# A change to a kernel

A Trainium2 kernel in raw Bass. Each change is traced through the code before it is run; then its result is given, and at the end why.

## The inputs

From the reference program:

~~~python
kernel_name = 'mk_hybrid_d1_jaxref_r8_64d692'
~~~

The reference program's inputs, by name, type and shape:

~~~text
L0_attn_a_x: float32 [16, 256, 128]
L0_attn_a_wq: float32 [128, 128]
L0_attn_a_bq: float32 [128]
L0_attn_a_wk: float32 [128, 128]
L0_attn_a_bk: float32 [128]
L0_attn_a_wv: float32 [128, 128]
L0_attn_a_bv: float32 [128]
L0_attn_a_wo: float32 [128, 128]
L0_attn_a_bo: float32 [128]
L0_attn_b_W_qkv: float32 [128, 384]
L0_attn_b_b_qkv: float32 [384]
L0_attn_b_W_proj: float32 [128, 128]
L0_attn_b_b_proj: float32 [128]
L0_ffn_Wr: float32 [128, 8]
L0_ffn_Wg: float32 [8, 128, 512]
L0_ffn_Wu: float32 [8, 128, 512]
L0_ffn_Wd: float32 [8, 512, 128]
~~~

## The kernel

This version passes the check below. Parts that the changes do not touch are left out, as marked.

~~~python
from contextlib import ExitStack
import concourse.bass as bass
from concourse import mybir
F32 = mybir.dt.float32
BF16 = mybir.dt.bfloat16
I32 = mybir.dt.int32
ALU = mybir.AluOpType
ACT = mybir.ActivationFunctionType
AX_X = mybir.AxisListType.X
P = 128
B, T, D = 16, 256, 128
H, HD = 16, 8
NBLK = B * T // P
TERMS = 6
ROWS = TERMS * HD
E, HID = 8, 512
# ... lines 17 to 24 left out
NEG = -3.0e38
DEPTH_SCALE = float(12.0 ** -0.5)
PCH = 23
POS = [8 * (h // 8) + 4 * (h % 2) + (h % 8) // 2 for h in range(H)]
RING = 3
RSQRT_MAGIC = float(0x5F3759DF)
def after(eng, sem, value):
    if isinstance(value, int) and value <= 0:
        return
    eng.wait_ge(sem, value)
def fixed(eng, value):
    if not isinstance(value, int):
        eng.compute_val(value)
# ... lines 38 to 40 left out
def build(nc, A, out):
    with ExitStack() as ctx:
        def sb(name, shape, dt=F32):
            return ctx.enter_context(nc.sbuf_tensor(name, shape, dt))
# ... lines 45 to 48 left out
        def dram(name, shape, dt=F32):
            return nc.dram_tensor(name, shape, dt, kind="Internal").ap()
        psS = [psum("psS0"), psum("psS1")]
        psT = [psum("psT0"), psum("psT1")]
        psO = [psum("psO0"), psum("psO1")]
        psM = psum("psM")
        psN = psum("psN")
        x = sb("x", [P, NBLK, D])
        cst = sb("cst", [P, CST_COLS])
        mean_rstd = sb("mean_rstd", [P, NBLK, 2])
# ... lines 59 to 66 stand in the diff
        xT = [sb(f"xT{r}", [P, T]) for r in range(RING)]
        qk = sb("qk", [P, 2, T])
        rest = sb("rest", [P, 2, T])
        part = sb("part", [P, 2, 3, T], BF16)
# ... lines 71 to 78 stand in the diff
        rden = sb("rden", [P, H])
        on = sb("on", [P, D])
        onT = sb("onT", [P, D])
        head_ones = cst[:, CST_HEAD:CST_HEAD + P]
        absq = sb("absq", [P, T])
        junk = sb("junk", [P, 3, T])
        st = sb("st", [P, 4])
        row = sb("row", [1, 56])
        prow = sb("prow", [1, 8, H])
        half = sb("half", [1, 2, H])
# ... lines 89 to 95 left out
        gb = [pT[:].rearrange("p a (b c) -> p (a b) c", c=D), xn[:]]
# ... lines 97 to 124 left out
        scr_part = dram("scr_part", (2, P, TERMS, T), BF16)
        scr_m = dram("scr_m", (2, 8, 2, T), BF16)
# ... lines 127 to 131 left out
        s_const = sem("s_const")
        s_const_dve = sem("s_const_dve")
# ... lines 134 to 143 left out
        r_sem = {n: sem("R_" + n) for n in ["xn", "T_ps", "T", "lg_ps", "lg", "d12", "e12", "pickb", "cnt_ps", "cnt",
                                            "slots", "x"]}
        r_scat = [sem(f"R_scat{g}") for g in range(G)]
        r_gat = [[sem(f"R_gat{g}{q}") for q in range(4)] for g in range(G)]
        f_sem = {n: sem("F_" + n) for n in ["T_ps", "xT", "gu", "silu", "h", "hT_ps", "hTa", "hTb", "y_ps", "y"]}
        f_ld = [sem(f"F_ld{i}") for i in range(2)]
        f_st = [sem(f"F_st{i}") for i in range(2)]
        chain = [0]
        def link(ins):
            chain[0] += 1
# ... lines 154 to 160 stand in the diff
            L = Layer()
            L.tag, L.causal = tag, causal
            L.s = {n: sem(f"{tag}_{n}") for n in SEMS}
            L.w_in = sb(f"w_in{tag}", [P, 4, D])
            L.w_perm = sb(f"w_perm{tag}", [P, 2, D])
            L.b_in = sb(f"b_in{tag}", [1, 4, D])
            L.b_perm = sb(f"b_perm{tag}", [1, 2, D])
            L.b_col = sb(f"b_col{tag}", [P, 2])
            L.pe_hook = L.act_hook = L.dve_hook = L.pool_hook = L.sp_hook = None
            return L
        LA = layer("A", True)
        LB = layer("B", False)
        LB.s["pT"] = LB.s["exp"]
        def kcols(L):
            return 384 if L.causal else 512
# ... lines 176 to 182 stand in the diff
            last.then_inc(s["bcol_ps"], 1)
        def pe_step(pe, L, j, c, P_, V_, S_, T_, O_):
            s = L.s
            bS, bT, bO = j - 2, j - 3, j - 4
            rP, rS, rT, rO = c % 3, (c - 2) % 3, (c - 3) % 3, (c - 4) % 3
            cols = kcols(L)
            def pv_quad(b, r, q):
                after(pe, s["pT"], 16 * b + 4 * q + 4)
                if q % 2 == 0:
                    after(pe, s["oT"], 2 * (b - 1) + q // 2 + 1)
                for kb in range(2):
                    for i in range(4):
                        h = 4 * q + i
                        if kb == 0:
                            dst, src = (0, T), (0, T)
                        elif L.causal:
                            dst, src = (P, T), (T, T + P)
                        else:
                            dst, src = (0, T), (T, 2 * T)
                        o0 = (q % 2) * T
                        last = nc.tensor.matmul(psO[q // 2][32 * i:32 * i + 32, o0 + dst[0]:o0 + dst[1]],
                                                vp[r][:, kb, h, :], pT[:, h % 8, src[0]:src[1]],
                                                start=(kb == 0), stop=(kb == 1), skip_group_check=True)
                last.then_inc(s["PV"], 1)
            def out_transposes(qb):
                for q in range(4):
                    last = nc.tensor.transpose(psN[:, q * P:(q + 1) * P], oT[:, q, qb * P:(qb + 1) * P], ident[:])
                last.then_inc(s["tO_ps"], 1)
            def out_transpose_on(qb):
                after(pe, s["on"], 2 * bO + qb + 1)
                nc.tensor.transpose(psN[:, 0:P], on[:], ident[:]).then_inc(s["onT_ps"], 1)
            def out_project(qb):
                after(pe, s["onT"], 2 * bO + qb + 1)
                nc.tensor.matmul(psN[:, P:2 * P], onT[:], L.w_in[:, 3, :], start=True, stop=False)
                nc.tensor.matmul(psN[:, P:2 * P], ones_row[0:1, 0:P], L.b_in[0:1, 3, :],
# ... lines 218 to 264 stand in the diff
                        pv_quad(bO, rO, 3)
                if h == 1 and S_ and not L.causal:
                    after(pe, s["pool"], PCH * (j - 1))
                    after(pe, s["v"], bS)
                    after(pe, s["row"], 4 * j if P_ else 4 * min(j, B))
                    nc.tensor.matmul(psM[:, 0:2 * H], ones_row[0:1, 0:P],
                                     prow[0:1, 0:2, :].rearrange("p a h -> p (a h)"),
                                     start=True, stop=True, skip_group_check=True)
                    for u in range(2):
                        last = nc.tensor.matmul(psM[0:8, 2 * H + u:2 * H + u + 1],
                                                prow[0:1, 2, 8 * u:8 * u + 8], ones_row[0:1, 0:1],
                                                start=False, stop=True, skip_group_check=True)
                    last.then_inc(s["bc_ps"], 1)
                if h == (2 if L.causal else 3) and P_:
                    after(pe, s["xs"], j + 1)
                    if not L.causal:
# ... lines 281 to 286 left out
                    for k in range(2):
                        last = nc.tensor.transpose(psM[:, k * P:(k + 1) * P], xs[:, k, :], ident[:])
                    last.then_inc(s["xT_ps"], 1)
                if h == 5 and P_:
                    after(pe, s["xT"], j + 1)
                    for o in range(2):
                        last = nc.tensor.matmul(psM[:, o * T:(o + 1) * T], L.w_perm[:, o, :], xT[rP][:],
                                                start=(o == 0), stop=True, skip_group_check=True)
                    last.then_inc(s["qk_ps"], 1)
                if h == 12 and V_:
                    if not L.causal:
                        after(pe, s["bc"], 2 * (j - 1))
                    after(pe, s["m2"], 2 * bS + 1)
                    if P_:
                        after(pe, s["qk"], 2 * (j + 1))
                    else:
                        after(pe, s["qk"], 2 * B)
                    after(pe, s["v"], bS)
                    for k in range(2):
                        nc.tensor.matmul(psM[:, k * P:(k + 1) * P], xT[rS][:, k * P:(k + 1) * P], L.w_in[:, 2, :],
                                         start=(k == 0), stop=False, skip_group_check=True)
                        last = nc.tensor.matmul(psM[:, k * P:(k + 1) * P], ones_row[0:1, 0:P], L.b_in[0:1, 2, :],
                                                start=False, stop=True, skip_group_check=True)
                    last.then_inc(s["v_ps"], 1)
                if h == 14 and P_ and not L.causal:
                    after(pe, s["col"], 4 * j + 2)
                    after(pe, s["v"], bS + 1)
                    after(pe, s["bc"], 2 * (j - 1))
                    nc.tensor.matmul(psM[:, 0:T], head_ones, absq[:],
                                     start=True, stop=True, skip_group_check=True).then_inc(s["qsum_ps"], 1)
                if h == 15 and P_ and not L.causal:
                    after(pe, s["col"], 4 * j + 4)
                    after(pe, s["qsum"], j + 1)
                    for i in range(4):
                        last = nc.tensor.transpose(psM[0:1, i * P:(i + 1) * P], st[:, i:i + 1], ident[:])
                    last.then_inc(s["row_ps"], 1)
                if h == 4 and O_:
                    after(pe, s["oT"], 2 * bO + 2)
                    if T_:
                        after(pe, s["m2"], 2 * (bT + 1))
                    else:
                        after(pe, s["x1"], 2 * bO)
                    out_transposes(0)
                if h == 6 and O_:
                    out_transpose_on(0)
# ... lines 332 to 338 stand in the diff
                        after(pe, s["bc"], 2 * (j - 1))
                    max_transposes(bS, 0)
                if h == 11 and O_:
                    after(pe, s["x1"], 2 * bO + 1)
                    out_transposes(1)
                if h == 13 and O_:
                    out_transpose_on(1)
                if h == 14 and O_:
                    out_project(1)
                if L.pe_hook and isinstance(j, int):
                    L.pe_hook(pe, j, h)
        def act_setup(act, L):
            act.wait_ge(L.s["bcol_ps"], 1)
            nc.scalar.activation(L.b_col[:], psM[:, 0:2], ACT.Copy).then_inc(L.s["bcol"], 1)
            act.wait_ge(L.s["bcol"], 1)
        def act_step(act, L, j, c, P_, V_, S_, T_, O_):
            s = L.s
            bS, bT, bO = j - 2, j - 3, j - 4
            rP = c % 3
            cols = kcols(L)
            def split_copy(i):
# ... lines 360 to 362 left out
                src = qk if i == 0 else rest
                nc.scalar.activation(part[:, :, i, :], src[:], ACT.Copy).then_inc(s["split"], 1)
            def high_max(b, u, ring):
                after(act, s["mT"], 2 * b + u + 1)
                after(act, s["mscr"], 16 * (2 * b + u))
                if L.causal:
                    nc.scalar.activation(mrow[0:8, 0, :], (psM, psN)[u][0:8, 0:T], ACT.Copy).then_inc(s["m1"], 1)
                else:
                    after(act, s["bc"], 2 * (b + 1))
                    nc.scalar.activation(mrow[0:8, 0, :], (psM, psN)[u][0:8, 0:T], ACT.Identity,
                                         bias=neg_shift[ring][0:8, u:u + 1]).then_inc(s["m1"], 1)
            def evac_oT(b, half):
                after(act, s["PV"], 4 * b + 2 * half + 2)
                after(act, s["tO_ps"], 2 * b)
                nc.scalar.activation(oT[:, 2 * half:2 * half + 2, :], psO[half][:].rearrange("p (a t) -> p a t", a=2),
                                     ACT.Copy).then_inc(s["oT"], 1)
            def evac_onT(qb):
                after(act, s["onT_ps"], 2 * bO + qb + 1)
                after(act, s["y"], 2 * bO + qb)
                nc.scalar.activation(onT[:], psN[:, 0:P], ACT.Copy).then_inc(s["onT"], 1)
            for h in range(H):
                if h == 1 and T_:
                    high_max(bT, 1, (c - 3) % 3)
                if h == 2 and O_:
                    evac_oT(bO, 1)
                if h == (3 if L.causal else 4) and P_:
                    after(act, s["xT_ps"], j + 1)
                    after(act, s["v_ps"], j - 2)
                    nc.scalar.activation(xT[rP][:], psM[:, 0:T], ACT.Copy).then_inc(s["xT"], 1)
                if h in (6, 7) and P_:
                    after(act, s["qk_ps"], j + 1)
                    after(act, s["split"], 4 * j)
                    if not L.causal:
                        after(act, s["col"], 4 * j)
                    for o in (h - 6,):
                        nc.scalar.activation(qk[:, o, :], psM[:, o * T:(o + 1) * T], ACT.Identity,
                                             bias=L.b_col[:, o:o + 1]).then_inc(s["qk"], 1)
                if h == 7 and O_:
                    evac_onT(0)
                if h == 10 and S_:
                    high_max(bS, 0, (c - 2) % 3)
                if h == 14 and O_:
                    evac_onT(1)
                if L.act_hook and isinstance(j, int):
                    L.act_hook(act, j, h)
# ... lines 408 to 420 stand in the diff
                    split_copy(h // 12)
                if h == 8 and P_ and not L.causal:
                    after(act, s["qk"], 2 * j + 2)
                    after(act, s["qsum_ps"], j)
                    nc.scalar.activation(absq[:], qk[:, 0, :], ACT.Abs).then_inc(s["col"], 1)
                if h in (4, 10, 11) and P_ and not L.causal:
                    i = {4: 3, 10: 1, 11: 2}[h]
                    after(act, s["row_ps"], j)
                    after(act, s["col"], 4 * j)
                    src = (qk[:, 0, :], qk[:, 1, :], xT[rP][:])[i - 1]
                    if i == 3:
                        after(act, s["xT"], j + 1)
                    nc.scalar.activation(junk[:, i - 1, :], src, ACT.Square if i == 1 else ACT.Abs,
                                         accum_out=st[:, i:i + 1]).then_inc(s["col"], 1)
                if h == 13 and T_:
                    evac_oT(bT, 0)
# ... lines 437 to 444 left out
        def dve_step(dve, L, j, c, P_, V_, S_, T_, O_):
            s = L.s
            bS, bT, bO = j - 2, j - 3, j - 4
            rS = (c - 2) % 3
            C_ = not L.causal and (not isinstance(j, int) or 0 <= j - 1 < B)
# ... lines 450 to 455 left out
            def low_max(b, u, ring):
                after(dve, s["m1"], 2 * b + u + 1)
                shift = 0.0 if L.causal else neg_shift[ring][0:8, u:u + 1]
                nc.vector.scalar_tensor_tensor(out=mrow[0:8, 1, :], in0=(psM, psN)[u][0:8, 0:T], scalar=shift,
                                               in1=mrow[0:8, 0, :], op0=ALU.add,
                                               op1=ALU.subtract).then_inc(s["m2"], 1)
            def normalise(qb):
                after(dve, s["tO_ps"], 2 * bO + qb + 1)
                after(dve, s["onT_ps"], 2 * bO + qb)
                o4 = psN[:].rearrange("p (h c) -> p h c", c=32)
                nc.vector.reciprocal(rden[:], o4[:, :, HD]).then_inc(s["rden"], 1)
                after(dve, s["rden"], 2 * bO + qb + 1)
                nc.vector.tensor_tensor(out=on[:].rearrange("p (h c) -> p h c", c=HD), in0=o4[:, :, 0:HD],
                                        in1=rden[:].unsqueeze(2).to_broadcast([P, H, HD]),
                                        op=ALU.mult).then_inc(s["on"], 1)
            def residual(qb):
                after(dve, s["y"], 2 * bO + qb + 1)
                blk = x[:, bass.ds(2 * bO + qb, 1), :]
# ... lines 474 to 498 stand in the diff
                        blk = 2 * j + k
                        ins = nc.vector.tensor_scalar(xs[:, k, :].unsqueeze(1), x[:, bass.ds(blk, 1), :],
                                                      mean_rstd[:, bass.ds(blk, 1), 0:1].rearrange("p a b -> p (a b)"),
                                                      mean_rstd[:, bass.ds(blk, 1), 1:2].rearrange("p a b -> p (a b)"),
                                                      ALU.subtract, ALU.mult)
                    ins.then_inc(s["xs"], 1)
                if h == 2 and T_:
                    low_max(bT, 1, (c - 3) % 3)
# ... lines 507 to 510 left out
                if h == 3 and C_:
# ... lines 512 to 515 left out
                    nc.vector.tensor_scalar(prow[0:1, 7, :].bitcast(I32), prow[0:1, 6, :].bitcast(I32), -1.0,
                                            RSQRT_MAGIC, ALU.mult, ALU.add).then_inc(s["seed"], 1)
                if h == 1 and S_ and not L.causal:
                    r = (c - 2) % 3
                    after(dve, s["bc_ps"], j - 1)
                    after(dve, s["exp"], 16 * (j - 5) + 16)
                    nc.vector.tensor_copy(scb[r][:].rearrange("p a h -> p (a h)"),
                                          psM[:, 0:2 * H]).then_inc(s["bc"], 1)
                    nc.vector.tensor_copy(neg_shift[r][:], psM[0:8, 2 * H:2 * H + 2]).then_inc(s["bc"], 1)
                if h == 14 and P_ and not L.causal:
                    after(dve, s["qsum_ps"], j + 1)
                    after(dve, s["row_ps"], j)
                    nc.vector.tensor_reduce(st[:, 0:1], psM[:, 0:T], AX_X, ALU.max).then_inc(s["qsum"], 1)
                if h == 15 and P_ and not L.causal:
                    after(dve, s["row_ps"], j + 1)
                    after(dve, s["pool"], PCH * j)
                    for i, op in enumerate((ALU.max, ALU.add, ALU.max)):
                        for u in range(2):
                            src = psM[0:1, i * P:(i + 1) * P].rearrange("p (a u t i) -> p u a t i", a=2, u=2, i=HD)
                            ins = nc.vector.tensor_reduce(
                                row[0:1, 16 * i + 8 * u:16 * i + 8 * u + 8].rearrange("p (a t) -> p a t", a=2),
                                src[:, u], AX_X, op)
                        ins.then_inc(s["row"], 1)
                    nc.vector.tensor_reduce(row[0:1, 48:49], psM[0:1, 3 * P:4 * P], AX_X,
                                            ALU.max).then_inc(s["row"], 1)
                if h == 11 and P_ and L.causal:
                    split_rest(0)
                if h == 10 and S_:
                    low_max(bS, 0, (c - 2) % 3)
                if h == 13 and V_:
                    after(dve, s["v_ps"], bS + 1)
                    after(dve, s["PV"], 4 * (bS - 2))
                    nc.vector.tensor_copy(vp[rS][:, :, :, 0:HD],
                                          psM[:, 0:T].rearrange("p (k h c) -> p k h c", k=2, c=HD)).then_inc(s["v"], 1)
                if h == 12 and O_:
                    normalise(1)
                if h == 14 and P_ and L.causal:
# ... lines 553 to 557 left out
        def pool_step(pool, L, j, c, P_, V_, S_, T_, O_):
            s = L.s
            bT = j - 3
            if L.pool_hook and isinstance(j, int):
                L.pool_hook(pool, j, 0)
            if not L.causal and (not isinstance(j, int) or 0 <= j - 1 < B):
# ... lines 564 to 566 left out
                m05, p15 = half[0:1, 0, :], half[0:1, 1, :]
                mul, add = ALU.mult, ALU.add
                ops = [(W, fro, inf_x, mul), (V, W, inf_x, mul)]
                ops += [(NC, q_row, q_row, mul), (KK, k_col, k_col, mul), (NC, NC, KK, add), (NC, NC, m05, mul)]
                for it in range(3):
                    src = Y if it == 0 else S2
                    ops += [(W, src, src, mul), (W, W, V, mul), (W, W, m05, mul), (W, W, p15, add), (S2, src, W, mul)]
                ops += [(S2, S2, S2, add), (C, NC, S2, mul)]
# ... lines 575 to 583 left out
            if not L.causal and P_:
                nothing = zero[:, 0:1].unsqueeze(2).to_broadcast([P, 2, T])
                after(pool, s["qk"], 2 * (j + 1))
                after(pool, s["scr_w"], 96 * j)
                for n, (o, a, b_, op) in enumerate(((part[:, :, 0, :], qk[:], nothing, ALU.add),
                                                    (rest[:], qk[:], part[:, :, 0, :], ALU.subtract),
                                                    (part[:, :, 1, :], rest[:], nothing, ALU.add),
                                                    (part[:, :, 2, :], rest[:], part[:, :, 1, :], ALU.subtract))):
                    if n > 0:
                        after(pool, s["split"], 4 * j + n)
                    nc.gpsimd.tensor_tensor(out=o, in0=a, in1=b_, op=op).then_inc(s["split"], 1)
            if not L.causal and isinstance(j, int):
                L.pool_hook(pool, j, H)
            if L.causal and T_:
                fixed(pool, 16 * bT + 1)
                for h in range(H):
                    after(pool, s["exp"], 16 * bT + h + 1)
                    if h < H - 1:
# ... lines 602 to 608 stand in the diff
                        L.pool_hook(pool, j, h + 1)
        def sp_step(sp, L, j, c, P_, V_, S_, T_, O_):
            s = L.s
            bS, bT = j - 2, j - 3
            def max_rows(b, u, r):
                ready, read, written = (fixed(sp, v) for v in (2 * b + u + 1, 32 * (2 * b + u), 16 * (2 * b + u + 1)))
                after(sp, s["m2"], ready)
                after(sp, s["mrow"], read)
                sp.dma_start(scr_m[u], mrow[:]).then_inc(s["mscr"], 16)
                after(sp, s["mscr"], written)
                for par in range(2):
                    sp.dma_start(qst[r][64 * par + ROWS:64 * par + ROWS + 2, 4 * u:4 * u + 4, :],
                                 scr_m[u, 4 * par:4 * par + 4].rearrange("t k q -> k t q")).then_inc(s["mrow"], 16)
# ... lines 622 to 624 left out
            if T_:
                max_rows(bT, 1, (c - 3) % 3)
            beside(0)
            if not isinstance(j, int) or 0 <= j - 1 < B:
# ... lines 629 to 637 left out
                sp.dma_start(scr_part[1, :, 0:3:2, :], k3[:, 0:1, :].to_broadcast([P, 2, T])).then_inc(s["scr_w"], 16)
# ... lines 639 to 641 left out
                after(sp, s["ST"], scored)
                after(sp, s_mset, 2 * RING)
                for o, st in enumerate((qst, kst)):
                    for par in range(2):
                        sp.dma_start(st[r][64 * par:64 * par + ROWS, :, :],
                                     scr_part[o, 64 * par:64 * par + 64].rearrange("(t i) r q -> (i r) t q", t=8)
                                     ).then_inc(s["stack"], 16)
            beside(1)
            if S_:
                max_rows(bS, 0, (c - 2) % 3)
            beside(2)
            beside(3)
# ... lines 654 to 659 stand in the diff
                for d in range(3):
                    step(eng, L, j + d, (7 + d) % 3, True, True, True, True, True)
            for j in range(B, B + 4):
                step(eng, L, j, j % 3, *flags(j))
        def dve_ln_stats(dve, lo, hi, done):
            for k in range(lo, hi):
                ins = nc.vector.bn_stats(bn6[:, k, :], x[:, k, :])
            link(ins)
            for k in range(lo, hi):
                ins = nc.vector.bn_aggr(mean_rstd[:, k, :], bn6[:, k, :])
            link(ins)
            dve_ln_root(lo, hi, done)
        def dve_ln_root(lo, hi, done):
            ve, y, a = (nwt[:, i, lo:hi] for i in range(3))
            link(nc.vector.tensor_scalar(ve, mean_rstd[:, lo:hi, 1], EPS, None, ALU.add))
            rsqrt(ve, y, a)
            nc.vector.tensor_copy(mean_rstd[:, lo:hi, 1], y).then_inc(done, 1)
        def rsqrt(v, y, a):
            link(nc.vector.tensor_scalar(a.bitcast(I32), v.bitcast(I32), 1, None, ALU.logical_shift_right))
            link(nc.vector.tensor_scalar(y.bitcast(I32), a.bitcast(I32), -1.0, RSQRT_MAGIC, ALU.mult, ALU.add))
            for _ in range(3):
                link(nc.vector.scalar_tensor_tensor(out=a, in0=y, scalar=-0.5, in1=y, op0=ALU.mult, op1=ALU.mult))
                link(nc.vector.tensor_tensor(out=a, in0=a, in1=v, op=ALU.mult))
                link(nc.vector.scalar_tensor_tensor(out=y, in0=a, scalar=1.5, in1=y, op0=ALU.add, op1=ALU.mult))
        def tiles_done(p, count):
            return 16 * ((count + 1 - p) // 2)
        def ffn_over(eng, l):
            eng.wait_ge(f_sem["y"], TILES * (l + 1))
            for i in range(2):
                eng.wait_ge(f_st[i], tiles_done(i, TILES * (l + 1)))
        def layer_over(eng, L):
            s = L.s
            for name, count in (("x1", 2 * B), ("y", 2 * B), ("exp", 16 * B), ("PV", 4 * B), ("oT", 2 * B),
                                ("onT", 2 * B), ("stack", 64 * B), ("mrow", 64 * B), ("v", B), ("split", 4 * B),
                                ("pT", 16 * B)):
                eng.wait_ge(s[name], count)
        logit_bank = [psM, psO[0]]
        count_bank = [psM, psO[1]]
        def dve_ln_at(dve, h, lo, done, times):
            if h < 8:
                for k in (lo + 2 * h, lo + 2 * h + 1):
                    ins = nc.vector.bn_stats(bn6[:, k, :], x[:, k, :])
                if h == 7:
                    link(ins)
            elif h < 10:
                for k in range(lo + 8 * (h - 8), lo + 8 * (h - 7)):
                    ins = nc.vector.bn_aggr(mean_rstd[:, k, :], bn6[:, k, :])
                link(ins)
# ... lines 708 to 714 left out
        def pe_tokens(pe, n, i):
            g, r = n % G, r_sem
            pe.wait_ge(r["xn"], GBLK * n + 4 * i + 4)
            if i > 0:
                pe.wait_ge(r["T"], 4 * n + i)
            for m in range(4):
                last = nc.tensor.transpose(psM[:, m * P:(m + 1) * P],
                                           xn[:, g * GBLK + 4 * i + m, :], ident[:])
            last.then_inc(r["T_ps"], 1)
        def pe_logits(pe, n, i):
            g, r = n % G, r_sem
            pe.wait_ge(r["T"], 4 * n + (4 if g == 0 else i + 1))
            for m in range(4):
                k = 4 * i + m
                last = nc.tensor.matmul(logit_bank[g][:, E * k:E * k + E], xnT[i][:, m * P:(m + 1) * P], wr[:],
                                        start=True, stop=True, skip_group_check=True)
            last.then_inc(r["lg_ps"], 1)
        def pe_counts(pe, n):
# ... lines 733 to 735 left out
            ps = count_bank[g]
            nc.tensor.matmul(ps[:, 0:P], triu[:], rhs, start=True, stop=True, skip_group_check=True)
            nc.tensor.matmul(ps[:, P:2 * P], onesb[:], rhs, start=True, stop=True,
                             skip_group_check=True).then_inc(r["cnt_ps"], 1)
# ... lines 740 to 743 left out
        def act_tokens(act, n, i):
# ... lines 745 to 747 left out
            nc.scalar.activation(xnT[i][:], psM[:], ACT.Copy).then_inc(r["T"], 1)
        def act_weights(act, n):
            r = r_sem
            act.wait_ge(r["d12"], n + 1)
            nc.scalar.activation(e1[:], v12[:, 2, :], ACT.Exp).then_inc(r["e12"], 1)
# ... lines 753 to 766 left out
        def dve_route_part(dve, n, stage):
# ... lines 768 to 778 left out
            if stage < 2:
                i = stage
                link(nc.vector.tensor_reduce(v12[:, i, :], lg[:], AX_X, ALU.max))
                link(nc.vector.tensor_tensor(out=ea[:], in0=lg[:], in1=wide(v12[:, i, :]), op=ALU.is_equal))
                link(nc.vector.tensor_tensor(out=ea[:], in0=ea[:], in1=desc, op=ALU.mult))
                link(nc.vector.tensor_reduce(slotf[:, 0, :], ea[:], AX_X, ALU.max))
                link(nc.vector.tensor_tensor(out=pick[i][:], in0=desc, in1=wide(slotf[:, 0, :]), op=ALU.is_equal))
            if stage == 0:
                link(nc.vector.scalar_tensor_tensor(out=lg[:], in0=pick[0][:], scalar=-1e38, in1=lg[:],
                                                    op0=ALU.mult, op1=ALU.add))
            if stage == 1:
                nc.vector.tensor_tensor(out=v12[:, 2, :], in0=v12[:, 1, :], in1=v12[:, 0, :],
                                        op=ALU.subtract).then_inc(r["d12"], 1)
                nc.vector.tensor_tensor(out=pickb[:], in0=pick[0][:], in1=pick[1][:],
                                        op=ALU.add).then_inc(r["pickb"], 1)
            if stage == 2:
                dve.wait_ge(r["e12"], n + 1)
                link(nc.vector.tensor_scalar(slotf[:, 0, :], e1[:], 1.0, None, ALU.add))
# ... lines 797 to 803 left out
            if stage == 3:
                link(nc.vector.tensor_copy(ea[:], cnt))
                for sh in (1, 2, 4, 8):
                    nc.vector.tensor_copy(b[:, 0:sh, :], a[:, 0:sh, :])
                    link(nc.vector.tensor_tensor(out=b[:, sh:, :], in0=a[:, sh:, :], in1=a[:, :GBLK - sh, :], op=ALU.add))
                    a, b = b, a
            if stage == 4:
                link(nc.vector.tensor_scalar(pc[:, 0, :], a[:, GBLK - 1, :], float(P - 1), None, ALU.add))
# ... lines 812 to 814 left out
            if stage == 5:
                link(nc.vector.tensor_copy(pc[:, 0, :], pci[:, 0, :]))
                c, d = 0, 1
                for sh in (1, 2, 4):
                    nc.vector.tensor_copy(pc[:, d, 0:sh], pc[:, c, 0:sh])
                    link(nc.vector.tensor_tensor(out=pc[:, d, sh:], in0=pc[:, c, sh:], in1=pc[:, c, :E - sh], op=ALU.add))
                    c, d = d, (2 if d == 1 else 1)
                link(nc.vector.tensor_tensor(out=pc[:, 3, :], in0=end, in1=pc[:, 0, :], op=ALU.subtract))
            if stage == 6:
                link(nc.vector.tensor_tensor(out=b[:], in0=a[:], in1=cnt, op=ALU.subtract))
                link(nc.vector.tensor_tensor(out=a[:], in0=b[:], in1=pre, op=ALU.add))
                link(nc.vector.tensor_tensor(out=b[:], in0=a[:], in1=pc[:, 3, :].unsqueeze(1).to_broadcast(shape),
                                             op=ALU.add))
                for i in range(2):
                    link(nc.vector.tensor_tensor(out=a[:], in0=b[:], in1=pick[i][:], op=ALU.mult))
                    link(nc.vector.tensor_reduce(slotf[:, i, :], a[:], AX_X, ALU.add))
            if stage == 7:
# ... lines 832 to 834 left out
                link(nc.vector.tensor_reduce(tef[:], cmpt[:], AX_X, ALU.add))
# ... lines 836 to 860 left out
        def dve_add_expert(n, k, i):
            blk = x[:, bass.ds(k, 1), :]
            w = wgt[0][:, i, bass.ds(k, 1)]
            nc.vector.scalar_tensor_tensor(out=blk, in0=gb[0][:, bass.ds(2 * k + i, 1), :], scalar=w,
                                           in1=blk, op0=ALU.mult, op1=ALU.add).then_inc(r_sem["x"], 1)
# ... lines 866 to 870 left out
        def dve_combine_1(dve, n, q):
            dve.wait_ge(r_gat[1][q], 16 * 8 * (n // G + 1))
            for i in range(2):
                for k in range(4 * q, 4 * q + 4):
                    blk = x[:, GBLK + k, :]
                    nc.vector.scalar_tensor_tensor(out=blk, in0=gb[1][:, 2 * k + i, :], scalar=wgt[1][:, i, k:k + 1],
                                                   in1=blk, op0=ALU.mult, op1=ALU.add).then_inc(r_sem["x"], 1)
                dve.wait_ge(r_sem["x"], 2 * GBLK * n + 8 * q + 4 * (i + 1))
        def tile_loop(step, eng, l, second=None, window=None, between=None, last=None):
            start = TILES - 2 - GBLK
            for k in range(4):
                step(eng, l, k, k % 2)
            for lo, hi in ((4, NT - 3), (NT - 3, start), (start, TILES - 2)):
# ... lines 884 to 887 left out
                with eng.Fori(lo, hi - 3, 4) as k:
                    for d in range(4):
                        step(eng, l, k + d, d % 2)
                        if lo == start and between is not None:
                            between(eng, l, k + d - start)
            for k in range(TILES - 2, TILES + 2):
                step(eng, l, k, k % 2)
                if last is not None:
                    last(eng, l, k - TILES + 2)
        def live(k, d):
            return not isinstance(k, int) or 0 <= k + d < TILES
        def pe_tile(pe, l, k, p):
            f, n0 = f_sem, l * TILES
            def tokens(t, p):
                after(pe, f_ld[p], 8 * (n0 + t - p) + 16)
                after(pe, f["xT"], n0 + t)
                nc.tensor.transpose(psM[:, 0:P], xin[p][:], ident[:]).then_inc(f["T_ps"], 1)
            if isinstance(k, int) and k == 0:
                tokens(0, 0)
            if live(k, 0):
# ... lines 908 to 911 left out
                nc.tensor.matmul(psS[p][:], xTt[p][:], wg[:, bass.ds(e, HID)], start=True, stop=True)
                nc.tensor.matmul(psT[p][:], xTt[p][:], wu[:, bass.ds(e, HID)],
# ... lines 914 to 916 left out
            if live(k, -1):
                after(pe, f["h"], n0 + k)
                for half_, done in ((0, "hTa"), (1, "hTb")):
                    after(pe, f[done], n0 + k - 1)
                    for m in range(2):
                        hb = 2 * half_ + m
                        last = nc.tensor.transpose(psO[half_][:, m * P:(m + 1) * P],
                                                   hh[1 - p][:, hb * P:(hb + 1) * P], ident[:])
                    last.then_inc(f["hT_ps"], 1)
            if live(k, -2):
# ... lines 927 to 930 left out
                for hb in range(HB):
                    last = nc.tensor.matmul(psN[:, 0:P], hT[p][:, hb, :], wd[:, bass.ds(e + hb * P, P)],
                                            start=(hb == 0), stop=(hb == HB - 1))
                last.then_inc(f["y_ps"], 1)
        def act_tile(act, l, k, p):
            f, n0 = f_sem, l * TILES
            def tokens(t, p):
                after(act, f["T_ps"], n0 + t + 1)
                after(act, f["gu"], n0 + t - 1)
                nc.scalar.activation(xTt[p][:], psM[:, 0:P], ACT.Copy).then_inc(f["xT"], 1)
# ... lines 941 to 944 left out
            if live(k, 0):
                after(act, f["gu"], n0 + k + 1)
                after(act, f["h"], n0 + k - 1)
                nc.scalar.activation(sg[p][:], psS[p][:], ACT.Silu).then_inc(f["silu"], 1)
# ... lines 949 to 953 left out
        def dve_tile(dve, l, k, p):
# ... lines 955 to 960 left out
            if live(k, 0):
                after(dve, f["silu"], n0 + k + 1)
                after(dve, f["hT_ps"], 2 * (n0 + k - 1))
                nc.vector.tensor_tensor(out=hh[p][:], in0=sg[p][:], in1=psT[p][:], op=ALU.mult).then_inc(f["h"], 1)
            if live(k, -2):
                after(dve, f["y_ps"], n0 + k - 1)
                after(dve, f_st[p], 8 * (n0 + k - 2 - p))
                nc.vector.tensor_copy(ysb[p][:], psN[:, 0:P]).then_inc(f["y"], 1)
# ... lines 969 to 1022 left out
        def sp_beside(sp, j, point):
            experts = slice(2 * point, 2 * point + 2)
# ... lines 1025 to 1046 left out
        def pe_beside(l):
            L, n = (LA, LB)[l], 2 * l
            def hook(pe, j, h):
                if j == 1 and h == 15:
                    pe.wait_ge(L.s["w_vo"], 64)
                if j == 17 and 2 <= h < 6:
                    if h == 2:
                        pe.wait_ge(s_wffn, 16 * 17)
                        pe.wait_ge(s_half, 4)
                        pe.wait_ge(L.s["v"], B - 1)
                        if l == 1:
                            pe.wait_ge(L.s["bc"], 2 * B)
# ... lines 1059 to 1064 left out
                if j == 17 and h == 11:
                    pe.wait_ge(L.s["m2"], 2 * B - 1)
                    pe_counts(pe, n)
                    pe.wait_ge(r_sem["cnt"], n + 1)
                if j == 19 and h in (0, 2, 4):
                    if h == 0:
                        pe.wait_ge(L.s["v"], B)
                    pe_tokens(pe, n + 1, h // 2)
                if j == 19 and h in (3, 6, 9):
                    if h == 3:
                        pe.wait_ge(L.s["oT"], 2 * B - 1)
# ... lines 1076 to 1091 left out
        def dve_beside(l):
            n = 2 * l
            def hook(dve, j, h):
# ... lines 1095 to 1100 left out
                if l == 0 and j == 1 and h == 15:
                    dve.wait_ge(s_mset, 2 * RING)
                    nc.vector.memset(half[0:1, 0, :], -0.5).then_inc(s_half, 1)
                    nc.vector.memset(half[0:1, 1, :], 1.5).then_inc(s_half, 1)
# ... lines 1105 to 1138 left out
        for l, L in enumerate((LA, LB)):
# ... lines 1140 to 1154 left out
            pipeline(sp_step, sp, LB)
            sp_ffn(sp, 1)
            sp.wait_ge(r_sem["x"], 2 * GBLK * 3)
            sp.dma_start(out_dram[:, 0:GBLK, :], x[:, 0:GBLK, :]).then_inc(s_out, 16)
            for q in range(4):
                lo = GBLK + 4 * q
                sp.wait_ge(r_sem["x"], 2 * GBLK * 3 + 8 * (q + 1))
                sp.dma_start(out_dram[:, lo:lo + 4, :], x[:, lo:lo + 4, :]).then_inc(s_out, 16)
            sp.wait_ge(s_out, 16 * 5)
# ... lines 1164 to 1175 stand in the diff
                    nc.gpsimd.memset(zero[:], 0.0).then_inc(s_zero, 1)
                ins = nc.gpsimd.memset(kst[r][:], -1.0)
            for r in range(RING):
                nc.gpsimd.memset(vp[r][:], 0.0).then_inc(s_mset, 1)
            pool.wait_ge(s_mset, RING)
            for r in range(RING):
                nc.gpsimd.memset(vp[r][:, :, :, HD:HD + 1], 1.0).then_inc(s_mset, 1)
            pipeline(pool_step, pool, LA)
            pool_scatter(pool, 0, range(17, 2 * GBLK))
# ... lines 1185 to 1199 left out
                tile_loop(act_tile, act, l)
                if l == 0:
                    ffn_over(act, 0)
                    act.wait_ge(r_sem["x"], 2 * GBLK)
                    pipeline(act_step, act, LB)
        @block.vector
        def _(dve):
            nc.vector.memset(ones_row[:], 1.0).then_inc(s_const_dve, 1)
            dve.wait_ge(s_xin, 16)
# ... lines 1209 to 1215 stand in the diff
                layer_over(dve, (LA, LB)[l])
                n = 2 * l + 1
                dve_ln_stats(dve, NBLK - 4, NBLK, s_ln[n])
                dve.wait_ge(s_ln[n], 2)
                dve_tokens(dve, n, NBLK - 4, NBLK)
                dve_route(dve, n)
                def gathered():
                    for q in range(4):
                        dve.wait_ge(r_gat[0][q], 16 * 8 * (l + 1))
                tile_loop(dve_tile, dve, l, window=gathered, between=dve_combine_0,
                          last=dve_ln_tail if l == 0 else None)
# ... lines 1227 to 1231 left out
        def _(pe):
            pe.wait_ge(s_const, 5)
# ... lines 1234 to 1270 left out
    shape, dtype = _OUTS[0]
# ... lines 1272 to 1275 left out
~~~

## The check

Each version is built for the chip and then run in the instruction-level simulator with its race detector on. The run must end, and the outputs must be finite and agree with the reference within bounds. A version can fail by a data race, a semaphore race, a deadlock, NaN or inf, wrong values, a read of memory that it has not written, or a refusal by the build. The simulator fills memory that was never written with NaN and refuses most reads of bytes that still belong to an earlier tile.

## Change 1, to the kernel above

~~~diff
--- before.py
+++ after.py
@@ -59,8 +59,8 @@
         bn6 = sb("bn6", [P, NBLK, 6])
         nwt = sb("nwt", [P, 3, NBLK])
         ident = sb("ident", [P, P])
-        identb = sb("identb", [P, P], BF16)
-        trib = sb("trib", [P, P], BF16)
+        tri = sb("tri", [P, T])
+        masked = sb("masked", [P, 2, 3 * P], BF16)
         tick = sb("tick", [1, 2])
         ones_row = sb("ones_row", [1, T])
         xs = sb("xs", [P, 2, D])
@@ -71,8 +71,7 @@
         qst = [sb(f"qst{r}", [P, 8, T], BF16) for r in range(RING)]
         kst = [sb(f"kst{r}", [P, 8, T], BF16) for r in range(RING)]
         vp = [sb(f"vp{r}", [P, 2, H, 32]) for r in range(RING)]
-        mx3 = sb("mx3", [P, 2, 3, 8])
-        mxu = sb("mxu", [P, 2, 2, 8])
+        mx3 = sb("mx3", [P, 2, 2, 8])
         mrow = sb("mrow", [8, 2, T], BF16)
         pT = sb("pT", [P, 8, 512])
         oT = sb("oT", [P, 4, T])
@@ -154,7 +153,7 @@
             ins.then_inc(s_chain, 1)
             nc.vector.wait_ge(s_chain, chain[0])
         SEMS = ["w", "w_vo", "wp", "bcol_ps", "bcol", "xs", "xT_ps", "xT", "qk_ps", "qk", "split", "scr_w", "stack",
-                "S", "mx", "mxu", "mT", "m1", "m2", "mscr", "mrow", "ST", "exp", "pT", "PV", "oT", "tO_ps",
+                "S", "mx", "mT", "m1", "m2", "mscr", "mrow", "ST", "exp", "pT", "PV", "oT", "tO_ps",
                 "rden", "on", "onT_ps", "onT", "y", "x1", "v_ps", "v",
                 "col", "qsum_ps", "qsum", "row_ps", "row", "pool", "bc_ps", "bc", "seed"]
         def layer(tag, causal):
@@ -176,7 +175,7 @@
         def pe_setup(pe, L):
             s = L.s
             pe.wait_ge(s["wp"], 4)
-            pe.wait_ge(s_const_dve, 2)
+            pe.wait_ge(s_const_dve, 1)
             for o in range(2):
                 last = nc.tensor.matmul(psM[:, o:o + 1], L.b_perm[0:1, o, :], ones_row[0:1, 0:1],
                                         start=(o == 0), stop=True, skip_group_check=True)
@@ -218,47 +217,46 @@
                                  start=False, stop=True).then_inc(s["y"], 1)
             def max_transposes(b, u):
                 for qb in range(2):
-                    src = mxu if L.causal else mx3
-                    last = nc.tensor.transpose((psM, psN)[u][0:8, qb * P:(qb + 1) * P], src[:, u, qb, :], ident[:])
+                    last = nc.tensor.transpose((psM, psN)[u][0:8, qb * P:(qb + 1) * P], mx3[:, u, qb, :], ident[:])
                 last.then_inc(s["mT"], 1)
             for h in range(H):
                 par, t = h % 2, h // 2
                 r64 = slice(64 * par, 64 * par + ROWS)
-                m64 = slice(64 * par, 64 * par + ROWS + 2)
+                m64 = slice(64 * (1 - par), 64 * (1 - par) + ROWS + 2)
+                def scores(half):
+                    ps, q_, k_ = psS[par], qst[rS], kst[rS]
+                    q0 = slice(half * P, half * P + P)
+                    n = P if L.causal and half == 0 else T
+                    c0 = (P if L.causal else T) * half
+                    return nc.tensor.matmul(ps[:, c0:c0 + n], q_[r64, t, q0], k_[r64, t, 0:n],
+                                            start=(half == 0), stop=True, skip_group_check=True)
+                def scores_t(half):
+                    ps, q_, k_ = psT[1 - par], qst[rT], kst[rT]
+                    q0 = P if L.causal and half == 1 else 0
+                    c0 = T * half
+                    return nc.tensor.matmul(ps[:, c0:c0 + T - q0], k_[m64, t, half * P:half * P + P], q_[m64, t, q0:T],
+                                            start=True, stop=True, skip_group_check=True)
                 if S_:
                     if h == 0:
                         after(pe, s["stack"], 64 * (bS + 1))
                     after(pe, s["mx"], 16 * bS + h - 1)
-                    ps, q_, k_ = psS[h % 2], qst[rS], kst[rS]
-                    if L.causal:
-                        for c0, k in ((0, 0), (P, 1)):
-                            nc.tensor.matmul(ps[:, c0:c0 + P], q_[r64, t, k * P:(k + 1) * P],
-                                             k_[r64, t, k * P:(k + 1) * P],
-                                             start=True, stop=False, skip_group_check=True)
-                            nc.tensor.matmul(ps[:, c0:c0 + P], identb[:], trib[:],
-                                             start=False, stop=True, skip_group_check=True)
-                        nc.tensor.matmul(ps[:, 2 * P:3 * P], q_[r64, t, P:T], k_[r64, t, 0:P],
-                                         start=True, stop=True, skip_group_check=True).then_inc(s["S"], 1)
-                    else:
-                        nc.tensor.matmul(ps[:, 0:T], q_[r64, t, 0:P], k_[r64, t, :],
-                                         start=True, stop=True, skip_group_check=True)
-                        nc.tensor.matmul(ps[:, T:2 * T], q_[r64, t, P:T], k_[r64, t, :],
-                                         start=True, stop=True, skip_group_check=True).then_inc(s["S"], 1)
+                    last_s = scores(0)
                 if T_:
                     if h % 8 == 0:
                         after(pe, s["mrow"], 32 * (2 * bT + h // 8 + 1))
                     after(pe, s["exp"], 16 * bT + h - 1)
-                    ps, q_, k_ = psT[h % 2], qst[rT], kst[rT]
-                    nc.tensor.matmul(ps[:, 0:T], k_[m64, t, 0:P], q_[m64, t, :],
-                                     start=True, stop=True, skip_group_check=True)
-                    q0 = P if L.causal else 0
-                    nc.tensor.matmul(ps[:, T:cols], k_[m64, t, P:T], q_[m64, t, q0:T],
-                                     start=True, stop=True, skip_group_check=True).then_inc(s["ST"], 1)
+                    last_t = scores_t(0)
+                if S_:
+                    last_s = scores(1)
+                    last_s.then_inc(s["S"], 1)
+                if T_:
+                    last_t = scores_t(1)
+                    last_t.then_inc(s["ST"], 1)
                 if T_ and h in (5, 9, 13):
                     pv_quad(bT, rT, (h - 5) // 4)
                 if h == 1:
                     if T_:
-                        after(pe, s["mxu"] if L.causal else s["mx"], (2 if L.causal else 16) * (bT + 1))
+                        after(pe, s["mx"], 16 * (bT + 1))
                         after(pe, s["x1"], 2 * bO)
                         max_transposes(bT, 1)
                     if O_:
@@ -332,7 +330,7 @@
                 if h == 8 and O_:
                     out_project(0)
                 if h == 9 and S_:
-                    after(pe, s["mxu"] if L.causal else s["mx"], 2 * bS + 1 if L.causal else 16 * bS + 8)
+                    after(pe, s["mx"], 16 * bS + 8)
                     after(pe, s["qk"], 2 * (j + 1) if P_ else 2 * B)
                     after(pe, s["v"], bS)
                     if not L.causal:
@@ -408,13 +406,14 @@
                 if T_:
                     after(act, s["ST"], 16 * bT + h + 1)
                     after(act, s["PV"], 4 * bT + h // 4 - 1)
+                    g = h ^ 1
                     if L.causal:
-                        nc.scalar.activation(pT[:, h % 8, 0:cols], psT[h % 2][:, 0:cols], ACT.Exp,
+                        nc.scalar.activation(pT[:, g % 8, 0:cols], psT[g % 2][:, 0:cols], ACT.Exp,
                                              scale=float(HD) ** -0.5).then_inc(s["exp"], 1)
                     else:
-                        i = POS[h]
+                        i = POS[g]
                         r = (c - 3) % 3
-                        nc.scalar.activation(pT[:, h % 8, 0:cols], psT[h % 2][:, 0:cols], ACT.Exp,
+                        nc.scalar.activation(pT[:, g % 8, 0:cols], psT[g % 2][:, 0:cols], ACT.Exp,
                                              scale=scb[r][:, 0, i:i + 1],
                                              bias=scb[r][:, 1, i:i + 1]).then_inc(s["exp"], 1)
                 if h in (9, 12) and P_ and L.causal:
@@ -474,25 +473,24 @@
                 nc.vector.tensor_tensor(out=blk, in0=blk, in1=psN[:, P:2 * P].unsqueeze(1),
                                         op=ALU.add).then_inc(s["x1"], 1)
             for h in range(H):
-                if L.causal and ((h == 8 and S_) or (h == 0 and T_)):
-                    b, u = (bS, 0) if h == 8 else (bT, 1)
-                    after(dve, s["mx"], 16 * b + 8 * u + 8)
-                    after(dve, s["mT"], 2 * b + u - 1)
-                    nc.vector.tensor_tensor(out=mxu[:, u], in0=mx3[:, u, 0:2, :], in1=mx3[:, u, 0:3:2, :],
-                                            op=ALU.max).then_inc(s["mxu"], 1)
                 if S_:
                     u = h // 8
                     pos = (h % 2) * 4 + (h % 8) // 2
                     after(dve, s["S"], 16 * bS + h + 1)
                     if h % 8 == 0:
-                        if L.causal:
-                            after(dve, s["mxu"], 2 * bS + u - 1)
-                        else:
-                            after(dve, s["mT"], 2 * bS + u - 1)
-                    n = 3 if L.causal else 2
-                    nc.vector.tensor_reduce(mx3[:, u, 0:n, pos:pos + 1].rearrange("p a b -> p (a b)"),
-                                            psS[h % 2][:, 0:kcols(L)].rearrange("p (a k) -> p a k", a=n),
-                                            AX_X, ALU.max).then_inc(s["mx"], 1)
+                        after(dve, s["mT"], 2 * bS + u - 1)
+                    if L.causal:
+                        after(dve, s["mx"], 16 * bS + h - 1)
+                        for qb, cols in ((0, slice(0, P)), (1, slice(P, 3 * P))):
+                            n = cols.stop - cols.start
+                            ins = nc.vector.tensor_tensor_reduce(
+                                out=masked[:, h % 2, cols], in0=psS[h % 2][:, cols], in1=tri[:, T - n:T], scale=1.0, scalar=NEG,
+                                op0=ALU.add, op1=ALU.max, accum_out=mx3[:, u, qb, pos:pos + 1])
+                    else:
+                        ins = nc.vector.tensor_reduce(mx3[:, u, :, pos:pos + 1].rearrange("p a b -> p (a b)"),
+                                                      psS[h % 2][:].rearrange("p (a k) -> p a k", a=2),
+                                                      AX_X, ALU.max)
+                    ins.then_inc(s["mx"], 1)
                 if h == 0 and P_:
                     after(dve, s["xT_ps"], j)
                     for k in range(2):
@@ -602,7 +600,7 @@
                         fixed(pool, 16 * bT + h + 2)
                     else:
                         nc.gpsimd.tensor_tensor(out=tick[:, 0:1], in0=tick[:, 1:2], in1=tick[:, 1:2], op=ALU.add)
-                    d = pT[:, h % 8, 0:384].rearrange("p (a k) -> p a k", a=3)[:, 0:3:2, :]
+                    d = pT[:, (h ^ 1) % 8, 0:384].rearrange("p (a k) -> p a k", a=3)[:, 0:3:2, :]
                     nc.gpsimd.affine_select(out=d, in_=d, compare_op=ALU.is_ge, fill=0.0, base=0,
                                             pattern=[[0, 2], [1, P]], channel_multiplier=-1).then_inc(s["pT"], 1)
                     if L.pool_hook and isinstance(j, int):
@@ -654,6 +652,10 @@
         def pipeline(step, eng, L):
             def flags(j):
                 return [0 <= j < B] + [0 <= j - d < B for d in (2, 2, 3, 4)]
+            if L.causal:
+                for j in range(B + 4):
+                    step(eng, L, j, j % 3, *flags(j))
+                return
             for j in range(7):
                 step(eng, L, j, j % 3, *flags(j))
             with eng.Fori(7, B - 2, 3) as j:
@@ -1164,12 +1166,12 @@
         @block.gpsimd
         def _(pool):
             nc.gpsimd.memset(ident[:], 0.0).then_inc(s_const, 1)
-            nc.gpsimd.memset(trib[:], 0.0).then_inc(s_const, 1)
+            nc.gpsimd.memset(tri[:], 0.0).then_inc(s_const, 1)
             nc.gpsimd.memset(tick[:], 0.0).then_inc(s_const, 1)
             pool.wait_ge(s_const, 3)
             nc.gpsimd.affine_select(out=ident[:], in_=ident[:], compare_op=ALU.not_equal, fill=1.0, base=0,
                                     pattern=[[-1, P]], channel_multiplier=1).then_inc(s_const, 1)
-            nc.gpsimd.affine_select(out=trib[:], in_=trib[:], compare_op=ALU.is_ge, fill=NEG, base=0,
+            nc.gpsimd.affine_select(out=tri[:, P:T], in_=tri[:, P:T], compare_op=ALU.is_ge, fill=NEG, base=0,
                                     pattern=[[-1, P]], channel_multiplier=1).then_inc(s_const, 1)
             for r in range(RING):
                 if r == 0:
@@ -1209,7 +1211,6 @@
             dve_ln_stats(dve, 0, 4, s_lnA)
             dve.wait_ge(s_lnA, 1)
             dve.wait_ge(s_const, 5)
-            nc.vector.tensor_copy(identb[:], ident[:]).then_inc(s_const_dve, 1)
             dve_setup(dve, LA)
             pipeline(dve_step, dve, LA)
             for l in range(2):
~~~

### Trace

1. Hunks in order.
- Buffers: `identb`, `trib`, `mxu` go. `tri` [P,256] F32 and `masked` [P,2,384] BF16 come. `mx3` shrinks to [P,2,2,8].
- Semaphore `mxu` goes, and `pe_setup` waits `s_const_dve` at 1.
- PE: the score matmuls are split into `scores(0)`, `scores_t(0)`, `scores(1)`, `scores_t(1)`. The transposed side takes head h^1. The max transposes wait on `mx`.
- ACT: exp uses g = h^1 for the bank, the pT slot and `POS`.
- DVE: causal maxima come from two `tensor_tensor_reduce` instructions. The `mxu` merge goes.
- Pool: the mask takes slot (h^1)%8. `tri` replaces `trib` in memset and select.
- `pipeline`: layer A is fully unrolled over 20 trips.
- The `identb` copy goes.

2. Space. Removed per partition: 256+256+192+128 = 832 B. Added: 1024+1536+128 = 2688 B. Growth is 1856 B. The total cannot be formed, as allocations are left out.

3. Constants. `s_const` still receives three memsets and two selects, so `wait_ge(s_const, 5)` is met. The select on `tri[:, P:T]` follows `pool.wait_ge(s_const, 3)`. Columns 0:128 stay zero; columns 128:256 hold NEG where key > query. DVE waits 5 before `pipeline(dve_step, dve, LA)`, so `tri` is complete before its first read. `s_const_dve` now reaches 1, by `ones_row`. The printed wait asks 1. Any other wait on 2 would be in left-out lines.

4. Does half 1 of `scores` accumulate on stale data? It has `start=(half == 0)`, so half 1 runs without first_mm. Half 0 writes all 128 partitions of bank psS[par], and per the Trainium skill's PSUM page its first_mm clears the bits of the whole 2 KiB bank on those quadrants. Causal: half 0 covers 0:128, half 1 covers 128:384. Layer B: 0:256 and 256:512. The columns are disjoint and the bits of half 1 are clear, so it overwrites. The matmuls issued between go to psT, a different bank.

5. `scores_t` uses `start=True` twice in one bank. The second clears only bits, and neither result accumulates. Columns are 0:256 and then 256:384 (causal, q0=128) or 256:512, which matches `pv_quad` sources.

6. Row tiles. `r64` starts at 64*par and `m64` at 64*(1-par), so a score matmul and a transposed one can overlap in the array. Do different row tiles ever write one bank at once? psS[par] is always fed from rows 64*par. psT[1-par] is always fed from rows 64*(1-par). At h=0: psS0 rows 0, psT1 rows 64. At h=1: psS1 rows 64, psT0 rows 0. No score bank sees two row tiles, so this collision closes. Both operands of each matmul start at the same partition.

7. Head swap. At h=0 PE computes head 1 in psT1; ACT has g=1, reads psT1, writes slot 1; Pool masks slot 1. At h=1 head 0 uses psT0 and slot 0. At h=15, head 14, slot 6. Bank reuse at step h is against step h-2, and `after(pe, s["exp"], 16 * bT + h - 1)` covers exps 0..h-2. Pair swaps stay inside a quad, so `pT >= 16b+4q+4` names heads 0..4q+3 exactly. Slot reuse: at h=8, slot 1 (head 9) was head 1, quad 0; the wait is PV 4bT+1. At h=12 it is 4bT+2, quad 1. Both match. The mrow wait at h%8==0 covers t=0..3 or 4..7, which both heads of a pair share. In layer B `POS[g]` follows the head as well.

8. Deadlock through the later S increment: S(h) now follows the waits for exp(h-2) and mrow. Does either need S(h)?
- h=8 waits mrow of (bT,1): transposes at PE h=1, `high_max` at ACT h=1, `low_max` at DVE h=2 after S(2), DMA by SP at the start of its step. None needs S(8).
- h=0 waits (bT,0), produced in the previous trip.
- exp(7) follows `evac_onT(0)`, which needs the PE transpose at h=6, while PE asks for exp(7) only at h=9.
- exp(10) follows `high_max(bS, 0)`, fed by PE h=9 and DVE reduces 0..7; PE asks at h=12.
- exp(14) follows the PE transpose at h=13 and DVE `normalise(1)` at h=12; PE asks in the next trip.
- exp(8) asks quad 0, issued at PE h=5; exp(12) asks quad 1, issued at h=9.
No printed cycle appears.

9. Causal maxima. For qb=0, n=128: psS columns 0:128 with `tri[:, 128:256]`, the diagonal. For qb=1, n=256: columns 128:384 with `tri[:, 0:256]`, zeros for keys 0..127 and the triangle for keys 128..255. The shapes agree. NEG plus an ordinary score stays within fp32, and bf16 holds -3e38. The accumulated maxima land in F32 `mx3[:, u, qb, pos]`. The PSUM page allows a VectorE instruction one tensor input from PSUM; here in0 is PSUM and in1 is SBUF. The BF16 output goes to SBUF, so the PSUM write-dtype rule does not apply.

10. `masked` reuse. Slot h%2 is rewritten after `mx >= 16*bS+h-1`, so step h-2 has completed; the slot is never read. Only the qb=1 instruction carries the `mx` increment. VectorE's queue is strict FIFO on the PSUM page, and a next op not held may start early, so does the increment also cover qb=0? Both are on one engine, pass one pipeline in order, and qb=1 is the longer instruction; nothing printed reorders them.

11. `mx3` reuse. At h%8==0, `after(dve, s["mT"], 2 * bS + u - 1)` means the transposes of (bS-1, u) are done. Readers: PE h=9 waits `mx` 16bS+8, eight heads of u=0. PE h=1 waits 16(bT+1), all sixteen. All eight positions are written before each read. psS reuse is still guarded by `mx`, including the two reads of the new pair.

12. Unrolling. The old loop starts at 7, 10, 13 with d=0..2, covering 7..15; then 16..19. The new range(20) gives the same trips, and j % 3 equals (7+d) % 3. The difference is that hooks guarded by `isinstance(j, int)` now also see j=7..15 in layer A. Printed hook conditions name j = 1, 17, 19, which fire once still. Other hook conditions are left out, so this stays open.

13. Weighing. No printed line yields a fault: banks, bits, slots, counts and masks agree. The riskiest new access is the overlap of opposite row tiles, with half 1 written without first_mm. It is closed by `start=(half == 0)` together with psS[par] and psT[1-par] each keeping a single row tile. Residual doubt sits with the hidden hooks and the new DVE instruction's build checks. The forecast is a pass.

Verdict before the run: it passes the check (chance of passing: 74 in 100).

### Result

The version passed the check.

## Why change 1 passed

A near version failed with a data race:

~~~text
RaceCondition: Single-core race (core 0)
WRITE(masked) without proper synchronization with prior op WRITE(masked) which is DVE instruction #76, but this WRITE is only synchronized with DVE instructions through #71.
Prior Instruction I-6221 : DVE TENSOR_TENSOR_REDUCE_ADD_MAX wait:S[A_S]>=1 out=[dt.bfloat16@masked_set:[[256, 128], [1, 128]], dt.float32@mx3_set:[[32, 128], [1, 1]]] in=[dt.float32@psS0_set:[[512, 128], [1, 128]], dt.float32@tri_set+128:[[256, 128], [1, 128]], -300000000000000000000000000000000000000, 1] isa_opcode=174 verify=True op_name=TENSOR_TENSOR_REDUCE_ADD_MAX rd1_en=True subdim=0 shape=CustomDveShape.TTSS imm2=0.0 row=1 perf_max=0 stateful=False 
[cut]
~~~

From that version to this one:

~~~diff
--- before.py
+++ after.py
@@ -61,5 +61,5 @@
         ident = sb("ident", [P, P])
         tri = sb("tri", [P, T])
-        masked = sb("masked", [P, T], BF16)
+        masked = sb("masked", [P, 2, 3 * P], BF16)
         tick = sb("tick", [1, 2])
         ones_row = sb("ones_row", [1, T])
@@ -481,8 +481,9 @@
                         after(dve, s["mT"], 2 * bS + u - 1)
                     if L.causal:
+                        after(dve, s["mx"], 16 * bS + h - 1)
                         for qb, cols in ((0, slice(0, P)), (1, slice(P, 3 * P))):
                             n = cols.stop - cols.start
                             ins = nc.vector.tensor_tensor_reduce(
-                                out=masked[:, 0:n], in0=psS[h % 2][:, cols], in1=tri[:, T - n:T], scale=1.0, scalar=NEG,
+                                out=masked[:, h % 2, cols], in0=psS[h % 2][:, cols], in1=tri[:, T - n:T], scale=1.0, scalar=NEG,
                                 op0=ALU.add, op1=ALU.max, accum_out=mx3[:, u, qb, pos:pos + 1])
                     else:
@@ -652,4 +653,8 @@
             def flags(j):
                 return [0 <= j < B] + [0 <= j - d < B for d in (2, 2, 3, 4)]
+            if L.causal:
+                for j in range(B + 4):
+                    step(eng, L, j, j % 3, *flags(j))
+                return
             for j in range(7):
                 step(eng, L, j, j % 3, *flags(j))
~~~

The likeliest place to break was `masked`, a scratch output that nothing reads but that two DVE instructions per head write. The near version declared `[P, T]` and wrote `masked[:, 0:n]`: columns 0:128 for qb=0, then 0:256 for qb=1, with no wait between.

Its message names the earlier write as DVE #76. The output of 128 columns on a row of 256, `tri_set+128` and S>=1 identify the first head's qb=0. The later write is cut off; it is likely the same head's qb=1, which is the next write of `masked` in the code, overlaps it and has no wait before it.

Two edits order this. `masked[:, h % 2, cols]` gives qb=0 columns 0:128 and qb=1 columns 128:384, so the pair is disjoint, and neighbouring heads use different slots. `after(dve, s["mx"], 16 * bS + h - 1)` holds a slot's reuse until heads 0..h-2 have incremented `mx`. The third edit, which unrolls layer A, does not bear on the reported write: S>=1 places that write in trip j=2, which the near version had already unrolled. Whether the pass also needed that edit is not shown.

The deciding rule comes from the message: a DVE write over an earlier DVE write needs synchronisation, and queue order is not enough. The Trainium skill's VectorE page shows a related same-engine hazard, for read after write only. Harm from the near version on a chip is not run; nothing printed reads `masked`.

The trace in hindsight. The forecast was right. Step 10 decided it in part: it found the `mx` wait that guards slot reuse. It did not set the two writes of one head against each other, columns 0:128 and 128:384, which is likely the pair that raced in the near version. Step 13 ranked the row-tile overlap as riskiest; the near failure lay in `masked`.

Step 10's cover of qb=0 by qb=1's increment partly rested on a guess ("nothing printed reorders them"); the message's wording "through #71" fits cover by queue position. The pass settles, for the checker, step 3's doubt about other `s_const_dve` waits, step 12's about left-out hooks, step 2's unformed total and step 13's about build checks of the new instruction.

To carry over. When one DVE reduction becomes two that also write a scratch output, check that their scratch columns are disjoint or that a wait or an explicit drain stands between the two, and that each reuse follows a wait or an explicit drain, even if nothing reads the scratch.
